# A change to a kernel

A Trainium2 kernel in raw Bass. Each change is traced through the code before it is run; then its result is given, and at the end why.

## The inputs

The reference program's inputs, by name, type and shape:

~~~text
x: float32 [6250, 128]
src: int32 [106250]
dst: int32 [106250]
edge_weight: float32 [106250]
L0_gnn_W1: float32 [257, 128]
L0_gnn_b1: float32 [128]
L0_gnn_W2: float32 [128, 128]
L0_gnn_b2: float32 [128]
L0_gnn_U1: float32 [256, 128]
L0_gnn_c1: float32 [128]
L0_gnn_U2: float32 [128, 128]
L0_gnn_c2: float32 [128]
L1_gnn_factors: float32 [6250, 128]
L1_gnn_Wm: float32 [256, 128]
L1_gnn_bm: float32 [128]
L1_gnn_Wc: float32 [256, 128]
L1_gnn_bc: float32 [128]
L2_gnn_W: float32 [4, 128, 32]
L2_gnn_a_l: float32 [4, 32]
L2_gnn_a_r: float32 [4, 32]
L3_gnn_W_in: float32 [2, 128, 128]
L3_gnn_W_out: float32 [2, 128, 128]
~~~

## The kernel

This version passes the check below. Parts that the changes do not touch are left out, as marked.

~~~python
from contextlib import ExitStack
import concourse.bass as bass
from concourse import mybir
P = 128
E = 106250
N = 6250
F = 128
HEADS = 4
HID = F // HEADS
EB = 512
CT = EB // P
NB = -(-E // EB)
NB += -NB % CT
EP = NB * EB
T = EP // P
TC = -(-T // P)
TL = T - (TC - 1) * P
NG = -(-N // EB)
NT = NG * CT
NP = NT * P
NR = -(-N // P)
CLEARED = (0, 16, 32)
GROUP_TILES = [min(CT, NR - g * CT) for g in range(NG)]
# ... lines 24 to 30 stand in the diff
ACT = mybir.ActivationFunctionType
F32 = mybir.dt.float32
BF16 = mybir.dt.bfloat16
I32 = mybir.dt.int32
# ... lines 35 to 58 left out
def gnn_program(nc, a, out):
    ctx = ExitStack()
    def sb(name, shape, dt=F32):
        return ctx.enter_context(nc.sbuf_tensor(name, shape, dt))
# ... lines 63 to 68 left out
    with ctx:
# ... lines 70 to 72 left out
        dst_d = dram("dst_rows", [T, P])
        last_dst_d = dram("tile_last_dst", [1, T])
        last_first_d = dram("tile_last_first", [1, T], BF16)
# ... lines 76 to 80 left out
        send_d = dram("sender_table", [NR * P, F])
# ... lines 82 to 85 left out
        scan_d = dram("scan_rows", [EP, F])
        att_scan_d = dram("attention_scan_rows", [EP, F + HEADS])
        ident = sb("ident", [P, P])
        x_nm = sb("x_nm", [P, NT, F])
        xT = sb("xT", [P, NP])
        src_cols = sb("src_cols", [P, T], I32)
        rank_cols = sb("rank_cols", [P, T])
        need_i = [sb(f"need_i{j}", [1, NG], I32) for j in range(3)]
# ... lines 94 to 99 stand in the diff
        w1 = sb("w1", [P, 2, F]); w1w = sb("w1w", [1, F]); b1 = sb("b1", [P, 1])
        w2 = sb("w2", [P, F]); b2 = sb("b2", [P, F])
        u1 = sb("u1", [P, 2, F]); c1 = sb("c1", [P, 1]); u2 = sb("u2", [P, F]); c2 = sb("c2", [P, F])
        wm = sb("wm", [P, 2, F]); bm = sb("bm", [P, 1]); wc = sb("wc", [P, 2, F]); bc = sb("bc", [P, 1])
# ... lines 104 to 106 left out
        gath_all = sb("gath", [P, 2 * STRETCH, CT, F + HEADS])
        gath = [gath_all[:, s, :, :] for s in range(2 * STRETCH)]
        gath_flat = gath_all[:, :, :, :].rearrange("p s c f -> p (s c f)")
        joint = [gath_flat[:, s * CT * 2 * F:(s + 1) * CT * 2 * F].rearrange("p (c f) -> p c f", f=2 * F) for s in range(RING)]
        factor = [gath_flat[:, s * CT * F:(s + 1) * CT * F].rearrange("p (c f) -> p c f", f=F) for s in range(SLOTS)]
# ... lines 112 to 121 left out
        RT = STRETCH * CT
        NS = NB // STRETCH
        over_head = sb("over_head", [P, RT * P])
        spare = [over_head[:, r * CT * F:(r + 1) * CT * F].rearrange("p (c f) -> p c f", f=F) for r in range(RT // CT)]
        tile_of = sb("tile_of", [P, RT]); head_of = sb("head_of", [P, HEADS]); head_ofT = sb("head_ofT", [HEADS, P])
        bar_c = sb("bar_c", [P, NS, P], BF16); first_c = sb("first_c", [P, NS, P], BF16); last_bar = sb("last_bar", [HEADS, T], BF16)
# ... lines 128 to 140 left out
        bank = [ps(f"bank{k}") for k in range(8)]
        agg, aggT, y_nm, prod = recv[0:2], scan, recv[2:4], [sb(f"prod{s}", [P, EB]) for s in range(2)]
        xT_new, recv_o = den, same
        firsts = x_new
        v_done = sem("v_done")
        a_done = sem("a_done")
        node_got = [sem(f"node_got{g}") for g in range(NG)]
# ... lines 148 to 178 left out
        gathered = [sem(f"gathered{s}") for s in range(RING)]
        e_gath_free = sem("e_gath_free")
        factor_out = [sem(f"factor_out{s}") for s in range(RING)]
        recv_in = [sem(f"recv_in{s}") for s in range(SLOTS)]
# ... lines 183 to 189 left out
        e_scan = sem("e_scan"); e_scan_free = sem("e_scan_free")
        e_back = sem("e_back"); e_back_free = sem("e_back_free")
        e_rows = sem("e_rows")
        stored = [sem(f"stored{s}") for s in range(SLOTS)]
        t_cb_free = sem("t_cb_free"); t_gath_free = sem("t_gath_free")
        rank_in = [sem(f"rank_in{h}") for h in range(2)]; e_rank_free = sem("e_rank_free")
# ... lines 196 to 200 left out
        with ExitStack() as pctx:
# ... lines 202 to 204 left out
            def carve(where, shape, dt=F32):
                n = shape[0] * (shape[1] if len(shape) > 1 else 1)
                words = n // {BF16: 2, U8: 4}.get(dt, 1)
# ... lines 208 to 228 left out
            end_f = psb("end_f", [P, NT])
# ... lines 230 to 250 left out
            full = (TC - 1) * P
            rest = E // P - full
            left = E % P
            with nc.Block() as block:
                @block.sync
                def _(sp):
                    sp.wait_ge(filled, 3)
                    sp.sem_inc(filled, -3)
                    for r, t in ((dst_r, a["dst"]), (src_r, a["src"])):
                        sp.dma_start(r[:, 0:TC - 1, :], t[0:full * P].rearrange("(c p k) -> p c k", p=P, k=P)).then_inc(loaded, 16)
# ... lines 261 to 334 left out
                def _(act):
# ... lines 336 to 355 left out
                    def keep_turned(q, s):
                        act.wait_ge(fac_turned, 1)
                        act.sem_inc(fac_turned, -1)
                        act.activation(hid[s % 2][:, :], bank[5 + s % 2][:, :], ACT.Copy).then_inc(facT, 1)
                    def store(q, s):
# ... lines 361 to 365 left out
                        act.activation(rows[s % 2][:, :, 0:F], bank[7][:, :].rearrange("p (t f) -> p t f", f=F), ACT.Copy).then_inc(a_done, 1)
# ... lines 367 to 379 left out
                def _(pool):
                    pool.memset(dst_r[:, TC - 1, :], N).then_inc(filled, 1)
                    pool.memset(src_r[:, TC - 1, :], 0).then_inc(filled, 1)
                    pool.memset(prev_r[:, 1:TC], N).then_inc(p_done, 1)
                    pool.memset(prev_r[:, 0:1], -1).then_inc(p_done, 1)
                    pool.memset(ident[:, :], 0.0).then_inc(p_done, 1)
                    pool.memset(eps[:, :], LN_EPS).then_inc(p_done, 1)
                    pool.memset(over_head[:, :], 0.0).then_inc(p_done, 1)
                    pool.memset(tail[:, :], float(EP)).then_inc(p_done, 1)
                    pool.iota(node_i[:, :], pattern=[[P, NT]], base=0, channel_multiplier=1).then_inc(p_done, 1)
# ... lines 390 to 392 left out
                    pool.affine_select(out=ident[:, :], in_=ident[:, :], compare_op=ALU.not_equal, fill=1.0, base=0,
                                       pattern=[[-1, P]], channel_multiplier=1).then_inc(ident_done, 1)
                    pool.affine_select(out=over_head[:, :], in_=over_head[:, :], compare_op=ALU.not_equal, fill=1.0, base=0,
                                       pattern=[[-1, RT * HEADS], [0, HID]], channel_multiplier=1).then_inc(ident_done, 1)
                    for g in range(4):
                        pool.wait_ge(tiles_ready, 1)
                        pool.sem_inc(tiles_ready, -1)
                        for t in range(quarter[g], quarter[g + 1]):
                            pool.indirect_dma_start(out=found[:, t, :], out_offset=None, in_=dst_d[:, :],
                                                    in_offset=bass.IndirectOffsetOnAxis(ap=tiles_i[:, t:t + 1], axis=0)).then_inc(found_in[g], 16)
                @block.vector
                def _(v):
                    def chain(ins):
                        ins.then_inc(v_done, 1)
                        v.wait_ge(v_done, 1)
                        v.sem_inc(v_done, -1)
# ... lines 409 to 430 left out
                    v.tensor_tensor(goes[:, :, 1:P], dst_f[:, :, 1:P], dst_f[:, :, 0:P - 1], ALU.is_equal).then_inc(v_done, 1)
                    v.tensor_tensor(goes[:, :, 0], dst_f[:, :, 0], prev_f[:, :], ALU.is_equal).then_inc(v_done, 1)
# ... lines 433 to 437 left out
                    for c in range(TC):
                        v.tensor_tensor_scan(rank_f[:, c, :], begins[:, c, :], begins[:, c, :], 0.0, ALU.add, ALU.max).then_inc(v_done, 1)
# ... lines 440 to 448 left out
                    for c in range(TC):
# ... lines 450 to 453 left out
                        v.tensor_copy(rank_cols[:, c * P:c * P + n], bank[c % 2][:, P:P + n]).then_inc(turn_free, 1)
# ... lines 455 to 470 left out
                    def count_tiles(lo, hi):
                        v.sem_inc(v_done, 1)
                        with v.Fori(lo // 2, hi // 2) as q:
                            for u in range(2):
                                v.wait_ge(v_done, 1)
                                v.sem_inc(v_done, -1)
                                v.tensor_scalar(junk[u][:, :], lasts[:, :], node_f[:, bass.ds(q * 2 + u, 1)], None, ALU.is_lt, ALU.add,
                                                accum_out=tiles[:, bass.ds(q * 2 + u, 1)]).then_inc(v_done, 1)
# ... lines 479 to 483 left out
                    def count_inside(lo, hi, g):
                        v.wait_ge(found_in[g], 16 * (hi - lo))
                        v.sem_inc(v_done, 1)
                        with v.Fori(lo // 2, hi // 2) as q:
                            for u in range(2):
                                v.wait_ge(v_done, 1)
                                v.sem_inc(v_done, -1)
                                v.tensor_scalar(junk[u][:, 0:P], found[:, bass.ds(q * 2 + u, 1), :], node_f[:, bass.ds(q * 2 + u, 1)], None, ALU.is_lt, ALU.add,
                                                accum_out=inside[:, bass.ds(q * 2 + u, 1)]).then_inc(v_done, 1)
# ... lines 493 to 499 left out
                    chain(v.scalar_tensor_tensor(start_f[:, :], tiles[:, :], float(P), inside[:, :], ALU.mult, ALU.add))
                    v.sem_inc(start_ready, 1)
                    chain(v.tensor_scalar(need_f[:, 0:NG - 1], start_f[0:1, CT:NT:CT], 1.0, float(EB - 1), ALU.max, ALU.add))
                    chain(v.tensor_copy(need_i[0][:, 0:NG - 1], need_f[:, 0:NG - 1]))
                    chain(v.tensor_scalar(need_i[0][:, 0:NG - 1], need_i[0][:, 0:NG - 1], EB.bit_length() - 1, None, ALU.logical_shift_right))
                    for j in (1, 2):
                        chain(v.tensor_scalar(need_i[j][:, 0:NG - 1], need_i[0][:, 0:NG - 1], NB - CLEARED[j], None, ALU.max))
                    v.wait_ge(turned, 1)
                    v.sem_inc(turned, -1)
                    chain(v.tensor_copy(start_t[:, :], bank[2][0:NT, 0:P]))
# ... lines 510 to 512 left out
                    chain(v.tensor_copy(end_f[:, :], bank[3][:, 0:NT]))
                    chain(v.tensor_tensor(lone[:, :], end_f[:, :], start_f[:, :], ALU.subtract))
                    chain(v.tensor_scalar(mask[:, :], lone[:, :], 1.0, None, ALU.min))
                    chain(v.tensor_scalar(inv_deg[:, :], lone[:, :], 1.0, None, ALU.max))
                    chain(v.reciprocal(inv_deg[:, :], inv_deg[:, :]))
# ... lines 518 to 523 stand in the diff
                    chain(v.tensor_tensor(lone[:, :], lone[:, :], node_f[:, :], ALU.add))
                    chain(v.tensor_copy(start_i[:, :], lone[:, :]))
                    for at in (start_i, end_i):
                        v.tensor_scalar(node_i[:, :], at[:, :], P - 1, 2, ALU.bitwise_and, ALU.logical_shift_left).then_inc(v_done, 1)
                        v.tensor_scalar(tiles_i[:, :], at[:, :], 7, CT - 1, ALU.logical_shift_right, ALU.bitwise_and).then_inc(v_done, 1)
# ... lines 529 to 534 left out
                def _(pe):
# ... lines 536 to 538 left out
                    for c in range(TC):
# ... lines 540 to 542 left out
                        pe.transpose(bank[c % 2][:, 0:P], src_f[:, c, :], ident[:, :])
                        pe.transpose(bank[c % 2][:, P:2 * P], rank_f[:, c, :], ident[:, :]).then_inc(turned, 1)
                    pe.wait_ge(heads_ready, 1)
                    pe.sem_inc(heads_ready, -1)
                    pe.transpose(bank[4][0:HEADS, 0:P], head_of[:, :], ident[:, :]).then_inc(turned, 1)
# ... lines 548 to 556 left out
                    def product(q, s):
# ... lines 558 to 561 left out
                        for c in range(CT):
                            ins = pe.matmul(bank[7][:, c * P:(c + 1) * P], hid[s % 2][:, c * P:(c + 1) * P], wm[:, 1, :], start=True, stop=True)
# ... lines 564 to 567 left out
                    pe.transpose(bank[2][0:NT, 0:P], start_f[:, :], ident[:, :]).then_inc(turned, 1)
                    pe.wait_ge(end_in, 16)
                    pe.sem_inc(end_in, -16)
                    pe.transpose(bank[3][:, 0:NT], end_t[:, :], ident[0:NT, 0:NT]).then_inc(turned, 1)
                    pe.wait_ge(turn_free, 2)
                    pe.sem_inc(turn_free, -2)
        t_gathered = [sem(f"t_gathered{s}") for s in range(2 * STRETCH)]
# ... lines 575 to 585 left out
        t_carryT = sem("t_carryT")
        t_dlastT = sem("t_dlastT")
        t_dcarryT = sem("t_dcarryT")
        t_sumT = sem("t_sumT")
# ... lines 590 to 596 stand in the diff
            norm = k in (1, 2, 3, 5)
            turn = k in (0, 1, 2, 3)
            makes_recv = k in (0, 1, 2)
            by_matmul = k in (0, 1, 2)
            wx, wa = {1: (u1[:, 0, :], u1[:, 1, :]), 2: (wc[:, 0, :], wc[:, 1, :]), 4: (w_in[:, 0, :], w_in[:, 1, :]),
                      5: (w_out[:, 0, :], w_out[:, 1, :])}.get(k, (None, None))
            back = u2 if k == 1 else ident
# ... lines 604 to 606 left out
            from_d = att_scan_d if k == 3 else scan_d
            to_d = {0: joint_d[:, 0:F], 2: att_d, 3: send_d, 4: send_d}.get(k)
            to_w = F + HEADS if k == 2 else F
            agg_ps, hid_ps, rows_ps, x_ps, tab_ps = bank[0:2], bank[2], bank[4:6], bank[6], bank[7]
# ... lines 611 to 613 left out
            ring = spare if k == 1 else [gath[j] for j in range(NG)] if k == 3 else gath[RING:2 * STRETCH] if k >= 4 else gath[SLOTS:2 * STRETCH]
            checked = (3, 7, 11) if k == 2 else (3, 7) if k == 3 else (3,)
            need = need_i[{1: 1, 3: 2}.get(k, 0)]
            got_before, scattered_before = started["node"], started["scatter"]
            tiles_of = [sum(GROUP_TILES[s::2]) for s in range(2)]
            def tiles(q, s):
                lo = (2 * q + s) * CT
                return slice(lo, lo + GROUP_TILES[2 * q + s])
            def nodes(q, s):
                return slice(tiles(q, s).start * P, tiles(q, s).stop * P)
# ... lines 624 to 630 stand in the diff
                    if k == 3:
                        pool.wait_ge(t_gath_free, 1)
                        pool.sem_inc(t_gath_free, -1)
                    elif g >= len(ring):
                        pool.wait_ge(n_gath_free, 1)
                        pool.sem_inc(n_gath_free, -1)
# ... lines 637 to 643 stand in the diff
                    for c in range(GROUP_TILES[2 * q + s]):
                        t = (2 * q + s) * CT + c
                        pool.indirect_dma_start(out=(first_score_d if k == 2 else first_d)[:, :],
                                                out_offset=bass.IndirectOffsetOnAxis(ap=start_i[:, t:t + 1], axis=0),
                                                in_=(score_o if k == 2 else recv_o)[s][:, c, :], in_offset=None).then_inc(scattered[s], 16)
                work = [(0, gather)] * gathers + [(8 if gathers else 0, scatter)] * makes_recv
                if work:
                    straight(NG, 2, *work)
                if makes_recv:
                    pool.wait_ge(n_recv_all, 1)
                    pool.sem_inc(n_recv_all, -1)
# ... lines 655 to 661 stand in the diff
                def store_table(q, s):
                    sp.wait_ge(n_tab, 1)
                    sp.sem_inc(n_tab, -1)
                    rows_d = to_d[nodes(q, s), :].rearrange("(t p) f -> p t f", p=P)
                    rows_s = x_nm[:, tiles(q, s), :] if k == 3 else {4: y_nm}.get(k, rows)[s][:, 0:GROUP_TILES[2 * q + s], 0:to_w]
# ... lines 667 to 672 left out
                def store_out(q, s):
# ... lines 674 to 676 left out
                    whole = min(CT, N // P - g * CT)
                    if whole:
                        sp.dma_start(out[g * EB:g * EB + whole * P, :].rearrange("(t p) f -> p t f", p=P), x_nm[:, g * CT:g * CT + whole, :]).then_inc(out_done, 16)
                    if whole < CT and N % P:
                        sp.dma_start(out[N - N % P:N, :], x_nm[0:N % P, N // P, :]).then_inc(out_done, 16)
                work = [(0, store_table)] * (to_d is not None) + [(0, store_receivers)] * makes_recv + [(0, store_out)] * (k == 5)
                if k == 0:
# ... lines 684 to 687 left out
                    sp.dma_start(scan_d[EP - CLEARED[1] * EB:EP, :].rearrange("(p r) f -> p r f", p=P),
                                 zero_c[:, :].unsqueeze(1).to_broadcast([P, CLEARED[1] * CT, F])).then_inc(cleared, 16)
                    per = T * HEADS // P
                    sp.dma_start(first_score_d[0:EP, :].rearrange("(p r) f -> p (r f)", p=P).rearrange("p (r f) -> p r f", f=P),
                                 low_c[:, :].unsqueeze(1).to_broadcast([P, per, P])).then_inc(cleared, 16)
                if k == 2:
                    flat = att_scan_d[EP - CLEARED[2] * EB:EP, :].rearrange("(p r) f -> p (r f)", p=P)
                    sp.dma_start(flat.rearrange("p (r f) -> p r f", f=P), zero_c[:, :].unsqueeze(1).to_broadcast([P, CLEARED[2] * CT * (F + HEADS) // P, P])).then_inc(cleared, 16)
# ... lines 696 to 701 left out
                if k == 5:
                    sp.wait_ge(out_done, 16 * (NG + (N % EB > P)))
            def vector(v):
                def chain(ins, n=1):
                    ins.then_inc(v_done, 1)
                    v.wait_ge(v_done, n)
                    v.sem_inc(v_done, -n)
                def tiled(t, w):
                    return t[:, 0:w * F].rearrange("p (t f) -> p t f", f=F)
                def aggregate(q, s):
# ... lines 712 to 716 left out
                    v.wait_ge(node_got[g], 16 * w * (got_before + 1))
# ... lines 718 to 773 left out
                def normalize(q, s):
# ... lines 775 to 779 left out
                    for c in range(w):
                        v.tensor_scalar(x[:, c, :], y[:, c, :], mv[s][:, c, 0:1], rstd[:, c:c + 1], ALU.subtract, ALU.mult).then_inc(v_done, 1)
# ... lines 782 to 830 left out
                def chain(ins):
                    ins.then_inc(a_done, 1)
                    act.wait_ge(a_done, 1)
                    act.sem_inc(a_done, -1)
# ... lines 835 to 934 left out
        def edge_phase(k):
# ... lines 936 to 942 left out
            def gpsimd(pool):
                def gather(q, s):
                    pool.wait_ge(e_gath_free, 1)
                    pool.sem_inc(e_gath_free, -1)
                    if k == 1 and q > 0:
                        pool.wait_ge(factor_out[s], 16)
                        pool.sem_inc(factor_out[s], -16)
                    for c in range(CT):
                        t = (q * RING + s) * CT + c
                        pool.indirect_dma_start(out=landed[s][:, c, 0:width], out_offset=None, in_=table[:, :],
                                                in_offset=bass.IndirectOffsetOnAxis(ap=src_cols[:, t:t + 1], axis=0)).then_inc(gathered[s], 16)
                straight(NB, RING, (0, gather))
                if k == 1:
                    for s in range(RING):
                        pool.wait_ge(factor_out[s], 16)
                        pool.sem_inc(factor_out[s], -16)
            def sync(sp):
                if expands:
                    sp.wait_ge(n_scat_all, 1)
                    sp.sem_inc(n_scat_all, -1)
                    sp.wait_ge(firsts_got, 16 * (firsts_before + TC))
                    by_tile = first_d[0:EP, :].rearrange("(b p c) f -> b p c f", p=P, c=CT)
                    for c in range(TC):
                        n = P if c < TC - 1 else TL
                        sp.dma_start(by_tile[c * P // CT:(c * P + n) // CT, 0, :, :], firsts[c // CT][0:n, c % CT, :]).then_inc(n_first_out, 16)
                    sp.wait_ge(n_first_out, 16 * TC)
                    sp.sem_inc(n_first_out, -16 * TC)
                def load(q, s):
                    sp.wait_ge(e_meta_free, 1)
                    sp.sem_inc(e_meta_free, -1)
                    if s % 2 == 0:
                        sp.wait_ge(e_rank_free, 1)
                        sp.sem_inc(e_rank_free, -1)
                        sp.dma_start(rank_pair[s // 2][:, :], rank_d[0, part(q, s // 2, SLOTS // 2, 2 * EB)].partition_broadcast(P)).then_inc(rank_in[s // 2], 16)
                    sp.dma_start(meta[s][:, :], meta_d[1, part(q, s, SLOTS, EB)].partition_broadcast(P)).then_inc(meta_in[s], 16)
                    sp.wait_ge(e_recv_free, 1)
                    sp.sem_inc(e_recv_free, -1)
                    sp.dma_start(recv[s][:, :, :], first_d[part(q, s, SLOTS, EB), :].rearrange("(p c) f -> p c f", c=CT)).then_inc(recv_in[s], 16)
                    sp.dma_start(wrow[s][:, :], weight_d[:, part(q, s, SLOTS, EB)]).then_inc(recv_in[s], 16)
                if expands:
                    steps(sp, NB, SLOTS, (0, load))
            def tensor(pe):
                def senders(q, s):
                    r = s % SLOTS
                    if expands:
                        pe.wait_ge(recv_in[r], 32)
                        pe.sem_inc(recv_in[r], -32)
# ... lines 990 to 995 left out
                    pe.wait_ge(gathered[s], (q + 1) * (16 * CT) + 16 * CT * rounds * before)
# ... lines 997 to 1014 left out
                def turn_back(q, s):
                    pe.wait_ge(e_scan, 1)
                    pe.sem_inc(e_scan, -1)
# ... lines 1018 to 1023 left out
            def scalar(act):
                def chain(ins):
                    ins.then_inc(a_done, 1)
                    act.wait_ge(a_done, 1)
                    act.sem_inc(a_done, -1)
                def hidden(q, s):
# ... lines 1030 to 1034 left out
                    act.wait_ge(gathered[s], (q + 1) * (16 * CT) + 16 * CT * rounds * before)
                    act.dma_start(factor_rows_d[part(q, s, RING, EB), :].rearrange("(p c) f -> p c f", c=CT), joint[s][:, :, F:2 * F]).then_inc(factor_out[s], 16)
# ... lines 1037 to 1041 left out
                def keep_rows(q, s):
# ... lines 1043 to 1046 left out
                    if not (isinstance(q, int) and q == 0 and s < SLOTS):
                        act.wait_ge(stored[r], 16)
                        act.sem_inc(stored[r], -16)
# ... lines 1050 to 1052 left out
                    act.dma_start(scan_d[part(q, s, RING, EB), :].rearrange("(p c) f -> p c f", c=CT), rows_flat[r][:, :, :]).then_inc(stored[r], 16)
                def load(q, s):
# ... lines 1055 to 1057 left out
                    act.dma_start(meta[r][:, :], meta_d[0, part(q, s, RING, EB)].partition_broadcast(P)).then_inc(meta_in[r], 16)
                steps(act, NB, RING, *[(0, hidden)] * expands, (3 if expands else 5, keep_rows), *[(0, load)] * (not expands))
                for s in range(SLOTS):
                    act.wait_ge(stored[s], 16)
                    act.sem_inc(stored[s], -16)
                    act.sem_inc(e_kept, 1)
            def vector(v):
# ... lines 1065 to 1068 left out
                def chain(ins):
                    ins.then_inc(v_done, 1)
                    v.wait_ge(v_done, 1)
                    v.sem_inc(v_done, -1)
                def same_receiver(q, s):
                    if s % 2 == 0:
                        v.wait_ge(rank_in[s // 2], 16)
                        v.sem_inc(rank_in[s // 2], -16)
                    v.wait_ge(e_same_free, 1)
                    v.sem_inc(e_same_free, -1)
                    for c in range(CT):
                        ins = v.tensor_scalar(same[s % 2][:, c, :], rank[s][:, c * P:(c + 1) * P], rank_cols[:, part(q, s * CT + c, SLOTS * CT, 1)], None, ALU.is_equal)
                    ins.then_inc(e_same, 1)
                def reduce(q, s):
# ... lines 1083 to 1089 left out
                    src = (msg_ps if expands else pre_ps)[s % 2][:, :]
                    go_on = meta[s][:, :]
                    chain(v.tensor_tensor_scan(scan[s % 2][:, :], go_on, src, scan[1 - s % 2][:, EB - 1:EB],
                                               ALU.add if expands else ALU.mult, ALU.max if expands else ALU.add))
                    v.sem_inc(e_msg_free if expands else e_pre_free, 1)
                    v.sem_inc(e_meta_free, 1)
                    v.sem_inc(e_scan, 1)
                if expands:
                    steps(v, NB, SLOTS, (0, same_receiver), (2, reduce))
                else:
# ... lines 1100 to 1105 stand in the diff
            firsts_before, scatters = started["firsts"], started["scatter"]
            def gpsimd(pool):
                pool.memset(over_head[:, :], 0.0).then_inc(over_cleared, 1)
                pool.wait_ge(over_cleared, 1)
                pool.sem_inc(over_cleared, -1)
                pool.affine_select(out=over_head[:, :], in_=over_head[:, :], compare_op=ALU.not_equal, fill=1.0, base=0,
                                   pattern=[[-1, RT * HEADS], [0, HID]], channel_multiplier=1).then_inc(over_made, 1)
            def sync(sp):
                sp.wait_ge(n_scat_all, 1)
                sp.sem_inc(n_scat_all, -1)
                sp.wait_ge(firsts_got, 16 * (firsts_before + TC))
                by_tile = first_d[0:EP, :].rearrange("(b p c) f -> b p c f", p=P, c=CT)
                for c in range(TC):
                    n = P if c < TC - 1 else TL
                    sp.dma_start(by_tile[c * P // CT:(c * P + n) // CT, 0, :, :], firsts[c // CT][0:n, c % CT, :]).then_inc(n_first_out, 16)
                sp.wait_ge(n_first_out, 16 * TC)
                sp.sem_inc(n_first_out, -16 * TC)
                def load(q, s):
                    sp.wait_ge(e_recv_free, 1)
                    sp.sem_inc(e_recv_free, -1)
                    if s % 2 == 0:
                        sp.wait_ge(e_rank_free, 1)
                        sp.sem_inc(e_rank_free, -1)
                        sp.dma_start(rank_pair[s // 2][:, :], rank_d[0, part(q, s // 2, SLOTS // 2, 2 * EB)].partition_broadcast(P)).then_inc(rank_in[s // 2], 16)
                    sp.dma_start(meta[s][0:1, :], meta_d[0:1, part(q, s, SLOTS, EB)]).then_inc(recv_in[s], 16)
                    sp.dma_start(recv[s][:, :, :], first_d[part(q, s, SLOTS, EB), :].rearrange("(p c) f -> p c f", c=CT)).then_inc(recv_in[s], 16)
                    sp.dma_start(factor[s][:, :, :], factor_rows_d[part(q, s, SLOTS, EB), :].rearrange("(p c) f -> p c f", c=CT)).then_inc(recv_in[s], 16)
                def store(q, s):
                    sp.wait_ge(e_rows, 1)
                    sp.sem_inc(e_rows, -1)
                    sp.dma_start(scan_d[part(q, s, SLOTS, EB), :].rearrange("(p c) f -> p c f", c=CT), rows_flat[s][:, :, :]).then_inc(stored[s], 16)
                steps(sp, NB, SLOTS, (0, load), (7, store))
            def tensor(pe):
                def senders(q, s):
                    pe.wait_ge(e_same, 1)
                    pe.sem_inc(e_same, -1)
                    if s % 2:
                        pe.sem_inc(e_rank_free, 1)
                    pe.wait_ge(e_pre_free, 1)
                    pe.sem_inc(e_pre_free, -1)
                    b = pre_ps[s % 2]
                    for c in range(CT):
                        o = b[:, c * P:(c + 1) * P]
                        pe.matmul(o, factor[s][:, c, :], ident[:, :], start=True, stop=False, is_transpose=True)
                        ins = pe.matmul(o, recv[s][:, c, :], same_ring[s][:, c, :], start=False, stop=True)
                    ins.then_inc(e_pre, 1)
                def go_row(q, s):
                    pe.wait_ge(recv_in[s], 48)
                    pe.sem_inc(recv_in[s], -48)
                    pe.wait_ge(e_go_free, 1)
                    pe.sem_inc(e_go_free, -1)
                    pe.matmul(go_ps[s % 2][:, :], ones_row[:, :], meta[s][0:1, :], start=True, stop=True).then_inc(e_go, 1)
                def turn_back(q, s):
                    pe.wait_ge(e_scan, 1)
                    pe.sem_inc(e_scan, -1)
                    pe.wait_ge(e_back_free, 1)
                    pe.sem_inc(e_back_free, -1)
                    for c in range(CT):
                        ins = pe.transpose(back_ps[s % 2][:, c * P:(c + 1) * P], scan[s % 2][:, c * P:(c + 1) * P], ident[:, :])
                    ins.then_inc(e_back, 1)
                steps(pe, NB, SLOTS, (0, go_row), (0, senders), (2, turn_back))
            def scalar(act):
                def chain(ins):
                    ins.then_inc(a_done, 1)
                    act.wait_ge(a_done, 1)
                    act.sem_inc(a_done, -1)
                def hidden(q, s):
                    act.wait_ge(e_pre, 1)
                    act.sem_inc(e_pre, -1)
                    act.sem_inc(e_recv_free, 1)
                    act.sem_inc(e_same_free, 1)
                    act.wait_ge(e_hid_free, 1)
                    act.sem_inc(e_hid_free, -1)
                    chain(act.activation(hid[s % 2][:, :], pre_ps[s % 2][:, :], ACT.Relu, bias=bm[:, 0:1]))
                    act.sem_inc(e_pre_free, 1)
                    act.sem_inc(e_hid, 1)
                def keep_rows(q, s):
                    act.wait_ge(e_back, 1)
                    act.sem_inc(e_back, -1)
                    act.sem_inc(e_scan_free, 1)
                    if not (isinstance(q, int) and q == 0):
                        act.wait_ge(stored[s], 16)
                        act.sem_inc(stored[s], -16)
                        act.sem_inc(e_kept, 1)
                    chain(act.activation(rows_flat[s][:, :, :], back_ps[s % 2][:, :].rearrange("p (c f) -> p c f", f=F), ACT.Copy))
                    act.sem_inc(e_back_free, 1)
                    act.sem_inc(e_rows, 1)
                steps(act, NB, SLOTS, (0, hidden), (2, keep_rows))
                for s in range(SLOTS):
                    act.wait_ge(stored[s], 16)
                    act.sem_inc(stored[s], -16)
                    act.sem_inc(e_kept, 1)
            def vector(v):
# ... lines 1199 to 1202 left out
                def chain(ins):
                    ins.then_inc(v_done, 1)
                    v.wait_ge(v_done, 1)
                    v.sem_inc(v_done, -1)
                def same_receiver(q, s):
                    if s % 2 == 0:
                        v.wait_ge(rank_in[s // 2], 16)
                        v.sem_inc(rank_in[s // 2], -16)
                    v.wait_ge(e_same_free, 1)
                    v.sem_inc(e_same_free, -1)
                    v.tensor_tensor(same_ring[s][:, :, :], rank[s][:, :].rearrange("p (c e) -> p c e", e=P),
                                    rank_cols[:, part(q, s, SLOTS, CT)].unsqueeze(2).to_broadcast([P, CT, P]), ALU.is_equal).then_inc(e_same, 1)
                def reduce(q, s):
# ... lines 1216 to 1224 left out
                    v.sem_inc(e_scan, 1)
# ... lines 1226 to 1229 left out
        def attention_phase():
# ... lines 1231 to 1234 left out
            def gpsimd(pool):
                def gather(q, s):
                    pool.wait_ge(t_gath_free, 1)
                    pool.sem_inc(t_gath_free, -1)
                    for c in range(CT):
                        t = (q * U + s) * CT + c
                        pool.indirect_dma_start(out=gath[s][:, c, :], out_offset=None, in_=att_d[:, :],
                                                in_offset=bass.IndirectOffsetOnAxis(ap=src_cols[:, t:t + 1], axis=0)).then_inc(t_gathered[s], 16)
                straight(NB, U, (0, gather))
            def sync(sp):
                sp.wait_ge(n_scat_all, 1)
                sp.sem_inc(n_scat_all, -1)
                sp.wait_ge(firsts_got, 16 * (firsts_before + TC))
                by_tile = first_score_d[0:EP, :].rearrange("(b p c) f -> b p c f", p=P, c=CT)
                for c in range(TC):
                    n = P if c < TC - 1 else TL
                    sp.dma_start(by_tile[c * P // CT:(c * P + n) // CT, 0, :, :], first_scores[0:n, c, :]).then_inc(n_first_out, 16)
                sp.wait_ge(n_first_out, 16 * TC)
                sp.sem_inc(n_first_out, -16 * TC)
                def load(q, b):
                    if not (isinstance(q, int) and q == 0):
                        sp.wait_ge(t_hold_free, 1)
                        sp.sem_inc(t_hold_free, -1)
                    sp.dma_start(score_in[b][:, :, :], first_score_d[part(q, b, 2, SB * EB), :].rearrange("(b p c) f -> p b (c f)", p=P, c=CT)).then_inc(t_score_in[b], 16)
                steps(sp, NS, 2, (0, load))
# ... lines 1260 to 1313 left out
            def scalar(act):
                def chain(ins):
                    ins.then_inc(a_done, 1)
                    act.wait_ge(a_done, 1)
                    act.sem_inc(a_done, -1)
# ... lines 1319 to 1348 left out
                def keep_rows(q, s):
                    act.wait_ge(e_back, 1)
                    act.sem_inc(e_back, -1)
                    if not (isinstance(q, int) and q * U + s < SLOTS):
                        act.wait_ge(stored[s % SLOTS], 16)
                        act.sem_inc(stored[s % SLOTS], -16)
# ... lines 1355 to 1360 left out
                    act.dma_start(att_scan_d[part(q, s, U, EB), :].rearrange("(p c) f -> p c f", c=CT), rows[s % SLOTS][:, :, :]).then_inc(stored[s % SLOTS], 16)
                steps(act, NB, U, (11, keep_rows), (9, keep_weighted), (0, scores), (1, stretch), phase=SB // 2)
                for s in range(SLOTS):
                    act.wait_ge(stored[s], 16)
                    act.sem_inc(stored[s], -16)
                    act.sem_inc(e_kept, 1)
            def vector(v):
# ... lines 1368 to 1370 left out
                def chain(ins):
                    ins.then_inc(v_done, 1)
                    v.wait_ge(v_done, 1)
                    v.sem_inc(v_done, -1)
# ... lines 1375 to 1384 left out
                def stretch(q, s):
# ... lines 1386 to 1404 left out
                    v.reduce_sum(max_c[:, 0:1], spread[:, 0:R], mybir.AxisListType.X).then_inc(v_done, 1)
# ... lines 1406 to 1410 left out
                    v.scalar_tensor_tensor(drop_c[:, :], max_c[:, 0:P], -1e9, bar, ALU.max, ALU.add).then_inc(v_done, 1)
# ... lines 1412 to 1417 left out
                    v.tensor_tensor_scan(sum_in[:, :], factor_c[b][:, :], weight_c[:, :], 0.0, ALU.mult, ALU.add).then_inc(v_done, 1)
                    v.tensor_tensor_scan(left_c[:, :], factor_c[b][:, :], zero_c[:, :], 1.0, ALU.mult, ALU.add).then_inc(v_done, 1)
                    v.wait_ge(v_done, 2)
                    v.sem_inc(v_done, -2)
                    v.tensor_scalar(spread[:, 0:R], tile_of[:, :], sum_in[:, P - 1:P], None, ALU.mult).then_inc(v_done, 1)
                    v.tensor_scalar(spread[:, R:2 * R], tile_of[:, :], left_c[:, P - 1:P], None, ALU.mult).then_inc(v_done, 1)
# ... lines 1424 to 1437 left out
                    v.reduce_sum(carried[:, :], spread[:, 0:R], mybir.AxisListType.X).then_inc(v_done, 1)
# ... lines 1439 to 1443 left out
                def weigh(q, s):
# ... lines 1445 to 1447 left out
                    v.tensor_tensor(wh_rows, wh_rows, w, ALU.mult).then_inc(t_weighted, 1)
                def add_up(q, s):
# ... lines 1450 to 1454 left out
                    v.sem_inc(e_scan, 1)
# ... lines 1456 to 1458 left out
        def run(*programs):
# ... lines 1460 to 1479 left out
                        vector(v)
        run(node_phase(0))
        for k in range(1, 6):
            if k == 2:
# ... lines 1484 to 1489 stand in the diff
                started["firsts"] += TC
            run(sweep, node_phase(k))
_INS = ['x', 'src', 'dst', 'edge_weight', 'L0_gnn_W1', 'L0_gnn_b1', 'L0_gnn_W2', 'L0_gnn_b2', 'L0_gnn_U1', 'L0_gnn_c1',
        'L0_gnn_U2', 'L0_gnn_c2', 'L1_gnn_factors', 'L1_gnn_Wm', 'L1_gnn_bm', 'L1_gnn_Wc', 'L1_gnn_bc', 'L2_gnn_W',
        'L2_gnn_a_l', 'L2_gnn_a_r', 'L3_gnn_W_in', 'L3_gnn_W_out']
def kernel(**inputs):
# ... lines 1496 to 1505 left out
    out = nc.dram_tensor("out_0_dram", (N, F), F32, kind="ExternalOutput").ap()
# ... lines 1507 to 1509 left out
~~~

## The check

Each version is built for the chip and then run in the instruction-level simulator with its race detector on. The run must end, and the outputs must be finite and agree with the reference within bounds. A version can fail by a data race, a semaphore race, a deadlock, NaN or inf, wrong values, a read of memory that it has not written, or a refusal by the build. The simulator fills memory that was never written with NaN and refuses most reads of bytes that still belong to an earlier tile.

## Change 1, to the kernel above

~~~diff
--- before.py
+++ after.py
@@ -24,7 +24,9 @@
 SLOTS = 4
 RING = 8
 STRETCH = 8
-assert NB % (2 * STRETCH) == 0 and STRETCH * CT * 4 == P
+TR = 2 * CT
+RUNS = T // TR
+assert RUNS % SLOTS == 0 and T % TR == 0 and NB % (2 * STRETCH) == 0 and STRETCH * CT * 4 == P
 BIG = 3.0e38
 LN_EPS = 1e-5
 ALU = mybir.AluOpType
@@ -94,6 +96,7 @@
         first_dst = sb("first_dst", [P, TC], I32)
         start_i = sb("start_i", [P, NT], I32)
         end_i = sb("end_i", [P, NT], I32)
+        end_row = sb("end_row", [P, NT], I32)
         mask = sb("mask", [P, NT])
         inv_deg = sb("inv_deg", [P, NT])
         eps = sb("eps", [P, 1])
@@ -518,6 +521,7 @@
                     chain(v.tensor_tensor(inv_deg[:, :], inv_deg[:, :], mask[:, :], ALU.mult))
                     chain(v.tensor_scalar(end_f[:, :], end_f[:, :], -1.0, 0.0, ALU.add, ALU.max))
                     chain(v.tensor_copy(end_i[:, :], end_f[:, :]))
+                    chain(v.tensor_copy(end_row[:, :], end_f[:, :]))
                     chain(v.tensor_scalar(node_f[:, :], node_f[:, :], float(EP), None, ALU.add))
                     chain(v.tensor_tensor(lone[:, :], start_f[:, :], node_f[:, :], ALU.subtract))
                     chain(v.tensor_tensor(lone[:, :], lone[:, :], mask[:, :], ALU.mult))
@@ -590,7 +594,20 @@
         t_below = sem("t_below")
         t_exp_v = sem("t_exp_v")
         t_exp_p = sem("t_exp_p")
-        started = {"node": 0, "scatter": 0, "firsts": 0, "edge": 0}
+        run_rows = [gath_flat[:, s * TR * F:(s + 1) * TR * F].rearrange("p (c f) -> p c f", f=F) for s in range(SLOTS)]
+        src_run, dst_run = over_head[:, 0:T].bitcast(I32), over_head[:, T:2 * T].bitcast(I32)
+        goes_on, goes_in = over_head[:, 2 * T:3 * T], over_head[:, T:2 * T]
+        dst_flat, flat_zero = over_head[:, 3 * T:4 * T], gath_flat[:, 0:T]
+        words = [over_head[:, 4 * T + i:4 * T + i + 1] for i in range(6)]
+        before_run, run_start, lead_end = (w.bitcast(I32) for w in words[0:3])
+        before_f, start_run, lead_len = words[3:6]
+        whole_all = over_head[:, 4 * T + P:4 * T + 2 * P]
+        whole_row = over_head[:, 4 * T + 2 * P:4 * T + 3 * P]
+        lead_rows, carries = prod[0][:, 0:F], prod[1][:, 0:P + 1]
+        run_filled, run_loaded, whole_ready, whole_turned = recv_in
+        lead_in, lead_out = rank_in
+        lead_summed, last_turned, carries_made, carries_turned = factor_out[0:4]
+        started = {"node": 0, "scatter": 0, "firsts": 0, "edge": 0, "mean": 0}
         def node_phase(k):
             gathers = 1 <= k <= 5
             dense = k in (1, 2, 4, 5)
@@ -624,7 +641,7 @@
             def gpsimd(pool):
                 def gather(q, s):
                     g = 2 * q + s
-                    if g == 0 or g - 1 in checked:
+                    if k <= 3 and (g == 0 or g - 1 in checked):
                         upto = min([c for c in checked if c >= g], default=NG - 1)
                         pool.wait_ge(e_kept, pool.value_load(need[0:1, upto:upto + 1], min_val=1, max_val=NB) if upto < NG - 1 else NB)
                         pool.sem_inc(n_rows_kept, 1)
@@ -637,7 +654,7 @@
                     for c in range(GROUP_TILES[g]):
                         t = g * CT + c
                         pool.indirect_dma_start(out=ring[g % len(ring)][:, c, 0:width], out_offset=None, in_=from_d[:, :],
-                                                in_offset=bass.IndirectOffsetOnAxis(ap=end_i[:, t:t + 1], axis=0)).then_inc(node_got[g], 16)
+                                                in_offset=bass.IndirectOffsetOnAxis(ap=(end_i if k <= 3 else end_row)[:, t:t + 1], axis=0)).then_inc(node_got[g], 16)
                 def scatter(q, s):
                     pool.wait_ge(n_recv_sc, 1)
                     pool.sem_inc(n_recv_sc, -1)
@@ -655,7 +672,7 @@
                     for c in range(TC):
                         pool.indirect_dma_start(out=first_scores[:, c, :] if k == 2 else firsts[c // CT][:, c % CT, :], out_offset=None, in_=(score_d if k == 2 else recv_d)[:, :],
                                                 in_offset=bass.IndirectOffsetOnAxis(ap=first_dst[:, c:c + 1], axis=0)).then_inc(firsts_got, 16)
-                if gathers:
+                if 1 <= k <= 3:
                     pool.sem_inc(e_kept, -NB)
                     pool.sem_inc(n_rows_kept, -1 - len(checked))
             def sync(sp):
@@ -1100,6 +1117,105 @@
                     steps(v, NB, SLOTS, (0, reduce))
             started["edge"] += 1
             return gpsimd, sync, tensor, scalar, vector
+        def mean_phase(k):
+            m = started["mean"]
+            summed_before = (T - 1) * m
+            gathered_before, stored_before = 16 * CT * (NB // RING) * (1 + m), 16 * (RUNS // SLOTS) * m
+            def run_row(t):
+                return run_rows[t // TR % SLOTS][:, t % TR, :]
+            by_run = scan_d[:, :].rearrange("(p t) f -> p t f", p=P)
+            def gpsimd(pool):
+                if m == 0:
+                    pool.memset(src_run[:, :], 0).then_inc(run_filled, 1)
+                    pool.memset(dst_run[:, :], N).then_inc(run_filled, 1)
+                    pool.memset(before_run[:, :], -1).then_inc(run_filled, 1)
+                    pool.iota(run_start[:, :], pattern=[[0, 1]], base=0, channel_multiplier=T).then_inc(run_filled, 1)
+                    pool.wait_ge(run_loaded, 16 * 5)
+                for t in range(T):
+                    j = t // TR
+                    if t % TR == 0 and j >= SLOTS:
+                        pool.wait_ge(e_scan, summed_before + (j - SLOTS + 1) * TR)
+                        pool.wait_ge(stored[j % SLOTS], stored_before + 16 * (j // SLOTS))
+                    pool.indirect_dma_start(out=run_row(t), out_offset=None, in_=send_d[:, :],
+                                            in_offset=bass.IndirectOffsetOnAxis(ap=src_run[:, t:t + 1], axis=0)).then_inc(gathered[t // CT % RING], 16)
+                for s in range(SLOTS):
+                    pool.wait_ge(stored[s], stored_before + 16 * (RUNS // SLOTS))
+                pool.indirect_dma_start(out=lead_rows[:, :], out_offset=None, in_=scan_d[:, :],
+                                        in_offset=bass.IndirectOffsetOnAxis(ap=lead_end[:, :], axis=0)).then_inc(lead_in, 16)
+                pool.wait_ge(lead_summed, m + 1)
+                pool.indirect_dma_start(out=scan_d[:, :], out_offset=bass.IndirectOffsetOnAxis(ap=lead_end[:, :], axis=0),
+                                        in_=lead_rows[:, :], in_offset=None).then_inc(lead_out, 16)
+                pool.wait_ge(lead_out, 16 * (m + 1))
+            def sync(sp):
+                if m == 0:
+                    sp.wait_ge(run_filled, 4)
+                    full = E // T
+                    for t, name in ((src_run, "src"), (dst_run, "dst")):
+                        sp.dma_start(t[0:full, :], a[name][0:full * T].rearrange("(p t) -> p t", t=T)).then_inc(run_loaded, 16)
+                        sp.dma_start(t[full:full + 1, 0:E - full * T], a[name][full * T:E].rearrange("(p t) -> p t", p=1)).then_inc(run_loaded, 16)
+                    with nc.allow_non_contiguous_dma("one word of each run"):
+                        sp.dma_start(before_run[1:P, :], a["dst"][0:(P - 1) * T].rearrange("(p t) -> p t", t=T)[:, T - 1:T]).then_inc(run_loaded, 16)
+                for j in range(RUNS):
+                    sp.wait_ge(e_scan, summed_before + (j + 1) * TR - 1)
+                    sp.dma_start(by_run[:, j * TR:(j + 1) * TR, :], run_rows[j % SLOTS]).then_inc(stored[j % SLOTS], 16)
+            def tensor(pe):
+                if m == 0:
+                    pe.wait_ge(whole_ready, 1)
+                    pe.matmul(bank[2][:, 0:P], whole_all[:, :], ident[:, :], start=True, stop=True).then_inc(whole_turned, 1)
+                pe.wait_ge(e_scan, summed_before + T - 1)
+                pe.transpose(bank[0][:, 0:P], run_row(T - 1), ident[:, :]).then_inc(last_turned, 1)
+                pe.wait_ge(carries_made, m + 1)
+                pe.transpose(bank[1][:, 0:P], carries[:, 0:P], ident[:, :]).then_inc(carries_turned, 1)
+            def scalar(act):
+                pass
+            def vector(v):
+                def chain(ins):
+                    ins.then_inc(v_done, 1)
+                    v.wait_ge(v_done, 1)
+                    v.sem_inc(v_done, -1)
+                if m == 0:
+                    v.wait_ge(run_loaded, 16 * 5)
+                    v.memset(flat_zero[:, :], 0.0).then_inc(v_done, 1)
+                    v.memset(carries[:, 0:1], 0.0).then_inc(v_done, 1)
+                    v.tensor_copy(before_f[:, :], before_run[:, :]).then_inc(v_done, 1)
+                    v.tensor_copy(start_run[:, :], run_start[:, :]).then_inc(v_done, 1)
+                    v.tensor_copy(dst_flat[:, :], dst_run[:, :]).then_inc(v_done, 1)
+                    v.wait_ge(v_done, 5)
+                    v.sem_inc(v_done, -5)
+                    v.tensor_tensor(goes_on[:, 1:T], dst_flat[:, 1:T], dst_flat[:, 0:T - 1], ALU.is_equal).then_inc(v_done, 1)
+                    v.tensor_tensor(goes_on[:, 0:1], dst_flat[:, 0:1], before_f[:, :], ALU.is_equal).then_inc(v_done, 1)
+                    v.wait_ge(v_done, 2)
+                    v.sem_inc(v_done, -2)
+                    chain(v.tensor_copy(goes_in[:, :], goes_on[:, :]))
+                    chain(v.memset(goes_in[:, 0:1], 1.0))
+                    chain(v.tensor_tensor_scan(dst_flat[:, :], goes_in[:, :], flat_zero[:, :], 1.0, ALU.mult, ALU.add))
+                    chain(v.reduce_sum(lead_len[:, :], dst_flat[:, :], mybir.AxisListType.X))
+                    v.tensor_tensor(start_run[:, :], start_run[:, :], lead_len[:, :], ALU.add).then_inc(v_done, 1)
+                    v.tensor_scalar(lead_len[:, :], lead_len[:, :], float(T), None, ALU.is_equal).then_inc(v_done, 1)
+                    v.wait_ge(v_done, 2)
+                    v.sem_inc(v_done, -2)
+                    chain(v.tensor_scalar(start_run[:, :], start_run[:, :], -1.0, None, ALU.add))
+                    chain(v.tensor_copy(lead_end[:, :], start_run[:, :]))
+                    chain(v.tensor_tensor(lead_len[:, :], lead_len[:, :], goes_on[:, 0:1], ALU.mult))
+                    v.tensor_copy(whole_all[:, :], lead_len[:, 0:1].to_broadcast([P, P])).then_inc(whole_ready, 1)
+                    v.wait_ge(whole_turned, 1)
+                    chain(v.tensor_copy(whole_row[:, :], bank[2][:, 0:P]))
+                for t in range(T):
+                    if t % CT == 0:
+                        v.wait_ge(gathered[t // CT % RING], gathered_before + 16 * CT * (t // (CT * RING) + 1))
+                    if t > 1:
+                        v.wait_ge(e_scan, summed_before + t - 1)
+                    if t > 0:
+                        v.scalar_tensor_tensor(run_row(t), run_row(t - 1), goes_on[:, t:t + 1], run_row(t), ALU.mult, ALU.add).then_inc(e_scan, 1)
+                v.wait_ge(e_scan, summed_before + T - 1)
+                v.wait_ge(last_turned, m + 1)
+                v.tensor_tensor_scan(carries[:, 1:P + 1], whole_row[:, :], bank[0][:, 0:P], 0.0, ALU.mult, ALU.add).then_inc(carries_made, 1)
+                v.wait_ge(lead_in, 16 * (m + 1))
+                v.wait_ge(carries_turned, m + 1)
+                v.scalar_tensor_tensor(lead_rows[:, :], bank[1][:, 0:P], goes_on[:, 0:1], lead_rows[:, :], ALU.mult, ALU.add).then_inc(lead_summed, 1)
+            started["edge"] += 1
+            started["mean"] += 1
+            return gpsimd, sync, tensor, scalar, vector
         def relation_phase():
             same_ring = [same[0], same[1]] + [d[:, :].rearrange("p (c e) -> p c e", e=P) for d in den]
             pre_ps, back_ps, go_ps = bank[0:2], bank[4:6], bank[6:8]
@@ -1484,6 +1600,8 @@
                 sweep = relation_phase()
             elif k == 3:
                 sweep = attention_phase()
+            elif k >= 4:
+                sweep = mean_phase(k)
             else:
                 sweep = edge_phase(k)
             if k <= 3:
~~~

### Trace

1. The hunks in order.
 - Constants: `TR = 2 * CT`, `RUNS = T // TR`, and a longer assert.
 - A new SBUF buffer `end_row` [P, NT] I32.
 - One added `tensor_copy` from `end_f` into `end_row`.
 - Aliases: `run_rows` and `flat_zero` on `gath_flat`; index, flag and word views on `over_head`; `lead_rows` and `carries` on `prod`; renamed semaphores of `recv_in`, `rank_in` and `factor_out`; `started["mean"]`.
 - `node_phase` gather: the `e_kept` wait only for `k <= 3`, the offsets from `end_row` for k above 3, and the closing decrement only for `1 <= k <= 3`.
 - A new `mean_phase` with pool, sync, tensor, an empty scalar and vector programs, on banks 0 to 2 and semaphores `e_scan`, `stored`, `gathered`.
 - Dispatch: `elif k >= 4: sweep = mean_phase(k)`.

2. Constants. 106250/512 rounds up to 208, and 208 is a multiple of 4, so NB = 208, EP = 106496, T = 832. TR = 8, RUNS = 104, 104 % 4 = 0, 832 % 8 = 0 and 208 % 16 = 0. The assert holds.

3. Sizes of the views. `over_head` has RT*P = 32*128 = 4096 words. The four T-wide views end at 3328, the six words at 3334, `whole_all` takes 3456 to 3584, `whole_row` 3584 to 3712. All fit and do not cross, apart from `goes_in` on the bytes of `dst_run`. That pair is ordered: `dst_flat` is copied from `dst_run` and waited for by `v.wait_ge(v_done, 5)` before `goes_in` is written. `gath_flat` has 16*4*132 = 8448 words. `run_rows` takes 4*8*128 = 4096 of them, slot 0 being words 0 to 1024. `flat_zero` takes words 0 to 832. The last view therefore lies inside `run_rows[0]`, rows 0 to 6 (832 = 6.5 rows of 128). `end_row` costs 52 words, or 208 bytes, per partition.

4. `end_row` is written from `end_f` after `chain(... end_f ... ALU.max)`, before `end_i` is reordered through the loop `for at in (start_i, end_i)`. It keeps the plain edge index. In the mean sweep, `by_run` views `scan_d` as "(p t)", so row p*832 + t is the edge itself, and `end_row` is the matching index.

5. Loading, first mean sweep (k = 4, m = 0). Pool fills `src_run`, `dst_run`, `before_run`, `run_start`, each incrementing `run_filled`. SP waits for 4. `full` = 106250 // 832 = 127, so 105664 edges go to partitions 0 to 126 and 586 to partition 127. That is two DMAs for each of two tensors plus one for `before_run`, five in all, or 80. Both consumers wait for `16 * 5`, which is every increment, so no partial count satisfies them.

6. Who touches slot 0 of `run_rows` first? On pool, right after `pool.wait_ge(run_loaded, 16 * 5)`, the loop starts: t = 0, j = 0, and the guard `j >= SLOTS` is false. `pool.indirect_dma_start(out=run_row(t), ...)` with `run_row(0)` = `run_rows[0][:, 0, :]` writes words 0 to 128. t = 1 to 6 write through word 896. None of them waits for anything further; the first gated t is 32.

7. On vector, `v.wait_ge(run_loaded, 16 * 5)` is followed at once by `v.memset(flat_zero[:, :], 0.0)`, writing words 0 to 832. Could some wait order the two? The vector has only `run_loaded` before the memset, set by SP's DMAs, and pool's gathers wait for that same semaphore. Pool does not wait for `v_done` or for any vector semaphore before j = 4. Vector does not wait for `gathered` until its later `for t in range(T)` loop. Neither precedes the other.

8. The overlap also has a later read: `chain(v.tensor_tensor_scan(dst_flat[:, :], goes_in[:, :], flat_zero[:, :], 1.0, ALU.mult, ALU.add))` reads the same 832 words as its second tensor, while the gathers may already have landed sender rows there. Conversely the memset may wipe out gathered rows 0 to 6. The Trainium skill's architecture page says that engines run in parallel and synchronise only through semaphores, and calls unsynchronised access to one memory a real hazard. DMA writes land from their own engines, so pool's issue order offers nothing either. The question of step 7 stays open and becomes a fault: a write-write and a write-read conflict on SBUF.

9. Remaining counts. `gathered`: edge_phase(1) leaves 26 rounds of 64, that is 1664 on each semaphore; the relation and attention phases use none of them. `gathered_before` = 64*26*(1+m) gives 1664 for m = 0. The first wait is for 1728, the last group (t = 828, semaphore 7, round 25) for 3328. It agrees.

10. `stored` and `e_scan`. For j = 4, pool waits for `e_scan` at 8 and `stored[0]` at 16. The sum at t = 8, which reads row 7 of run 0, is the eighth increment, so slot 0 is free then. SP stores run 0 at `e_scan` 7, when t = 7 has finished. For j = 103 SP waits for 831 = T - 1, reached at t = 831. The two closing waits for `stored` total 16*26 each. No cycle appears in these.

11. The renamed semaphores. `factor_out` is drained by pool at the end of edge_phase(1); `recv_in` and `rank_in` are decremented by each consumer shown. `whole_ready`, `lead_in` and `carries_made` have one producer each, with targets that grow with m. Pool's final `pool.wait_ge(lead_out, 16 * (m + 1))` stands in for the `e_kept` wait removed from the node gathers, on the same queue. The gather ring for k >= 4 starts at `gath[RING]`, word 4224, past `run_rows`.

12. Operands: the scan with `bank[0]` has one PSUM input; the last `scalar_tensor_tensor` likewise takes only `bank[1]` from PSUM. `goes_on[:, t:t + 1]` is a [P, 1] scalar. Pool touches no PSUM here. The left-out `run` cannot put an order between instructions in the middle of these two programs.

13. Weighing. The counters, layouts and operands hold up. The unordered alias of `flat_zero` on `run_rows[0]` is met at the start of the first mean sweep, when the pool gathers and the vector memset are released by the same count, on every schedule. Wrong sums would be only its consequence. With the race detector on, the forecast is a data race in SBUF between the gather into `run_row(0)` and the `flat_zero` memset.

Verdict before the run: it fails with a data race (chance of passing: 5 in 100).

### Result

The version failed with a data race.

~~~text
RaceCondition: Single-core race (core 0)
WRITE(gath) without proper synchronization with prior op WRITE(gath) which is DVE instruction #3403, but this WRITE is only synchronized with DVE instructions through #3402. The current op is SDMA packets on SWDGE queue 0 (qPoolDynamic) engines 0,1,2,3,4,5,6,7,8,9,10,11,12,13,14,15 (#2031 on engine 0).
Prior Instruction I-23847 : DVE Memset wait:S[recv_in1]>=80 out=[dt.float32@gath_set:[[8448, 128], [1, 832]]] mode=Const constant=0  update:S[v_done]++1
Current Instruction I-20319 :  PL DMACopy out=[dt.float32@gath_set:[[8448, 128], [1, 128]]] in=[dt.float32@sender_table_set:[[128, 6272], [1, 128]], dt.int32@over_head_set:[[4096, 128], [1, 1]], R[Pool_last_index_20317]] queue=qPoolDynamic mode=Copy oob_is_err=True cce_op=AluOpType.bypass single_packet=False ant_dge_precooked=False  update:S[gathered0]+=16
~~~

## Trying a fix

Steps 6 to 8 found this: DVE memset I-23847 (832 words of `flat_zero`) and Pool gather I-20319 (first 128 words) write the same bytes of `gath`, ordered only through DVE #3402. `flat_zero` needs words that the sweep's gathers leave alone; 832 start at `gath[RING]`.

~~~diff
--- before.py
+++ after.py
@@ -598,5 +598,6 @@
         src_run, dst_run = over_head[:, 0:T].bitcast(I32), over_head[:, T:2 * T].bitcast(I32)
         goes_on, goes_in = over_head[:, 2 * T:3 * T], over_head[:, T:2 * T]
-        dst_flat, flat_zero = over_head[:, 3 * T:4 * T], gath_flat[:, 0:T]
+        zero_at = RING * CT * (F + HEADS)
+        dst_flat, flat_zero = over_head[:, 3 * T:4 * T], gath_flat[:, zero_at:zero_at + T]
         words = [over_head[:, 4 * T + i:4 * T + i + 1] for i in range(6)]
         before_run, run_start, lead_end = (w.bitcast(I32) for w in words[0:3])
~~~

`flat_zero` moves to words 4224 to 5056, past the 4096 words of `run_rows` and inside the 8448 of `gath`. The node gathers that reuse them follow Pool's wait for `lead_summed`, which comes after the scan on vector. No count changes. The remaining risks are a fault hidden behind this one, such as a left-out waiter on `n_rows_kept`, a left-over count in a renamed semaphore, or an overlap on `prod`; the visible counts and layouts agree. Chance of passing: 77 in 100.

The patched version passed the check.

The pass confirms that moving `flat_zero` to words 4224 to 5056 removes the reported race, and that no other fault stops the simulated run; the patched version was not run on a chip. The patch cures the fault: it adds no wait, and the early gathers into `run_rows` may still run beside the flag work on vector. Nothing of the change is given up. The forecast's left-out waiter on `n_rows_kept` was a named risk, and no such fault appeared.

## Why change 1 failed

The rule comes from the message: an engine's write and a DMA's write to the same bytes need a synchronised order. A wait that both engines pass on the same count orders each of them after the loads, but not one after the other.

Before the change neither `flat_zero` nor `run_rows` existed, and each printed edge gather into the ring first waited for `e_gath_free` or `t_gath_free`.

A chip would likely be harmed (not run): sender rows could be zeroed or enter the scan as addends.

The trace in hindsight. The trace's forecast of a data race was right. Steps 3, 6 and 7 decided it: the alias, the ungated gathers for t = 0 to 31, and the shared `run_loaded` wait. The recount agrees on the other figures: first gated t = 32, `gathered` first target 1728, `stored` 416 per slot for m = 0.

Step 11 is false in "with targets that grow with m": `pe.wait_ge(whole_ready, 1)` has a fixed target and runs only when `m == 0`; `lead_in` and `carries_made` do grow.

Step 12 spoke about the left-out `run` without its lines; the message bears out, for the reported pair, that nothing there orders them. Step 10 is false in "The two closing waits": the loop `for s in range(SLOTS)` makes four, one per semaphore, and their target is 16 * 26 only for m = 0. The patched version bears out, in the simulator, the other counts and the operands of steps 9 to 12.

To carry over. When a change aliases a scratch constant onto a buffer that serves as a DMA ring, compare the word ranges. Where they overlap, a wait, an explicit drain or a barrier must put the gathers after the constant's last reader, or the constant's first write after the last reader of the gathered rows. A load count that both engines wait for does neither. Where the ranges are disjoint, as those of `flat_zero` and `run_rows` in the patch, no such wait is needed between the two.
